# A change to a kernel

A Trainium2 kernel in raw Bass. Each change is traced through the code before it is run; then its result is given, and at the end why.

## The inputs

From the reference program:

~~~python
kernel_name = 'mk_adaln_d2_jaxref_r8_ab4df4'
~~~

The reference program's inputs, by name, type and shape:

~~~text
L0_attn_x: float32 [4, 1024, 128]
L0_attn_Wi: float32 [512, 128]
L0_attn_conv_w: float32 [256, 1, 4]
L0_attn_conv_b: float32 [256]
L0_attn_Wx: float32 [96, 256]
L0_attn_Wdt: float32 [256, 64]
L0_attn_bdt: float32 [256]
L0_attn_A_log: float32 [256, 16]
L0_attn_Dp: float32 [256]
L0_attn_Wo: float32 [128, 256]
L0_ffn_router_w: float32 [8, 128]
L0_ffn_w_gate: float32 [8, 256, 128]
L0_ffn_w_up: float32 [8, 256, 128]
L0_ffn_w_down: float32 [8, 128, 256]
L0_c: float32 [4, 128]
L0_wmod: float32 [128, 768]
L1_attn_W_in: float32 [128, 772]
L1_attn_conv_w: float32 [512, 4]
L1_attn_conv_b: float32 [512]
L1_attn_dt_bias: float32 [4]
L1_attn_A_log: float32 [4]
L1_attn_D: float32 [4]
L1_attn_rms_w: float32 [256]
L1_attn_W_out: float32 [256, 128]
L1_attn_ln_g: float32 [128]
L1_attn_ln_b: float32 [128]
L1_ffn_gate_w: float32 [8, 128]
L1_ffn_gate_b: float32 [8]
L1_ffn_expert_bias: float32 [8]
L1_ffn_w1: float32 [8, 128, 512]
L1_ffn_b1: float32 [8, 512]
L1_ffn_w2: float32 [8, 512, 128]
L1_ffn_b2: float32 [8, 128]
L1_c: float32 [4, 128]
L1_wmod: float32 [128, 768]
~~~

## The kernel

This version passes the check below. Parts that the changes do not touch are left out, as marked.

~~~python
from contextlib import ExitStack
import concourse.bass as bass
from concourse import mybir
ALU = mybir.AluOpType
ACT = mybir.ActivationFunctionType
F32 = mybir.dt.float32
BF16 = mybir.dt.bfloat16
F16 = mybir.dt.float16
AX = mybir.AxisListType.X
P = 128
NBATCH = 4
SEQ = 1024
TOKENS = NBATCH * SEQ
TILES = TOKENS // P
BT = SEQ // P
COL = 512
NCOL = SEQ // COL
TAPS = 4
PAD = TAPS - 1
EPS = 1e-5
JITTER = 0.01
D_IN = 256
HALVES = D_IN // P
N0 = 16
RANK = 64
F0 = 256
NE = 8
D_STATE = 128
HEADS = 4
HD = D_IN // HEADS
F1 = 512
CHOICES = (2, 1)
SLOTS = tuple(c * TILES + NE for c in CHOICES)
ROW_NORMS = ((0, 1), (1, 0), (1, 1))
WIDTH = (3 * F0, 2 * F1 + F1 // P + P)
LATE = (144, 176)
class Memory:
    pass
SORTED_SEMS = ("copied turned turn_read up_done act_done ht_done out_done out_read fetched0 fetched1 fetched2 "
               "fetched3 fetched4 fetched5 fetched6 fetched7 stored0 stored1")
ROUTE_SEMS = "step chosen_done counted marked taken split spot_step"
def mamba(nc, a, m):
    UNITS = 2 * N0
    TOTAL = NBATCH * UNITS
    BS, CS, BUS, HS, DS, XS = 4, 5, 5, 6, 5, 3
    LEAD = 3
    on_pool = lambda g: g % UNITS % 4 == 2
    vector_products = [0]
    pool_products = [0]
# ... lines 50 to 57 stand in the diff
    half_of = lambda g: g % UNITS // N0
    kept_by_pool = lambda g: half_of(g) == 0 and on_pool(g)
    kept_by_act = lambda g: half_of(g) == 0 and not on_pool(g)
    act_kept, pool_kept = [0], [0]
    for g in range(TOTAL):
        act_kept.append(act_kept[-1] + (2 if kept_by_act(g) else 0))
        pool_kept.append(pool_kept[-1] + (1 if kept_by_pool(g) else 0))
# ... lines 65 to 71 stand in the diff
    SCALED = FIRST_MOMENTS + 2
    TAPPED = SCALED + TAPS
    DIAGONAL = TAPPED + HALVES
    OTHER_MOMENTS = DIAGONAL + TILES - BT + 6
    SHIFTED = OTHER_MOMENTS + 1
    MODULATED = SHIFTED + 7
    SILU_C, FIRST_ROOT, DECAY0, OTHER_ROOT, DECAY1 = 1, 3, 4, 6, 7
    def pieces(b, s):
        out = []
        if b == 0:
            if s == FIRST_MOD:
                out += [("columns", 0, 0)]
            if s == FIRST_LOW:
                out += [("low", 0, 1)]
            if FIRST_V <= s < FIRST_V + HALVES:
                out += [("v", 0, HALVES + s - FIRST_V)]
# ... lines 88 to 98 stand in the diff
                out += [("v", b + 1, s - V)]
        if b > 0 and s in TURN:
            out += [("hat", b - 1, TURN.index(s))]
        return out
    early_keys = [("turn", 0, 0), ("x", 0, 0), ("x", 0, 1), ("turn", 0, 1), ("low", 0, 0), ("v", 0, 0), ("v", 0, 1),
                  ("turn", 1, 0), ("turn", 1, 1), ("x", 0, 2), ("x", 0, 3), ("mod", 0, 0), ("mod", 0, 1), ("mod", 0, 2)]
    place, placed = {}, {}
    for key in early_keys:
        place[key] = len(place)
    for b in range(NBATCH):
        for s in range(UNITS):
            placed[b, s] = len(place)
            for key in pieces(b, s):
                place[key] = len(place)
    read = lambda *key: place[key] + 1
    with ExitStack() as ctx:
        sb = lambda name, shape, dt=F32: ctx.enter_context(nc.sbuf_tensor("ma_" + name, shape, dt))
        sem = lambda name: m.kept.enter_context(nc.semaphore("ma_" + name))
        y_ps = ctx.enter_context(nc.psum_tensor("y_ps", [P, HALVES, COL], F32))
        decay = [ctx.enter_context(nc.psum_tensor(f"decay_ps{i}", [P, COL], F32)) for i in range(DS)]
        piece = ctx.enter_context(nc.psum_tensor("piece_ps", [P, COL], F32))
        x_at = [sb(f"xp{i}", [P, HALVES, COL]) for i in range(XS)]
        xp = lambda b, c: x_at[(NCOL * b + c) % XS]
        sz = sb("sz", [P, HALVES, SEQ])
        delta = [sb(f"delta{r}", [P, HALVES, SEQ]) for r in range(2)]
        u = [sb(f"u{r}", [P, HALVES, SEQ]) for r in range(2)]
        low = sb("low", [RANK + 2 * N0, SEQ])
        row_b = [sb(f"row_b{i}", [P, COL]) for i in range(BS)]
        row_c = [sb(f"row_c{i}", [P, COL]) for i in range(CS)]
        bu = [sb(f"bu{i}", [P, HALVES, COL]) for i in range(BUS)]
        h = [sb(f"h{i}", [P, HALVES, COL]) for i in range(HS)]
        carry = sb("carry", [P, HALVES, N0])
        cT, scT = sb("cT", [P, 2, NBATCH]), sb("scT", [P, 2, NBATCH])
        dp0, rms = sb("dp0", [P, HALVES]), sb("rms", [P, HALVES])
        wo = sb("wo", [P, NBATCH, HALVES, P])
        hat = sb("hat", [P, BT, P])
        mean, var, shift = (sb(n, [P, BT]) for n in ("mean", "var", "shift"))
        rows = [nc.dram_tensor(f"bc_rows{b}", (2 * N0, SEQ), F32).ap() for b in range(NBATCH)]
        first_x, mod_loaded, taps_loaded, x_loaded, rest_loaded = (
            sem(n) for n in "first_x mod_loaded taps_loaded x_loaded rest_loaded".split())
        mod_done, prep, act_prep, pool_prep, xn_done, rows_moved = (
            sem(n) for n in "mod_done prep act_prep pool_prep xn_done rows_moved".split())
        (piece_done, piece_read, silu_done, z_silu_done, soft_step, ln_done, delta_done, u_done, stored, bu_done,
         decay_done, scan_done, product_done, pool_product_done, acc_done, yg_done, out_done, x_done, wo_done,
         counted, chain, var_log, rstd_done, shift_done, hat_done, logits_done, logits_read, modulated, act_carry,
         pool_carry) = (
            sem(n) for n in ("piece_done piece_read silu_done z_silu_done soft_step ln_done delta_done u_done stored "
                             "bu_done decay_done scan_done product_done pool_product_done acc_done yg_done out_done "
                             "x_done wo_done counted chain var_log rstd_done shift_done hat_done logits_done "
                             "logits_read modulated act_carry pool_carry").split())
        loaded_b = [sem(f"loaded_b{i}") for i in range(BS)]
        loaded_c = [sem(f"loaded_c{i}") for i in range(CS)]
        block = ctx.enter_context(nc.Block())
        col = lambda c: slice(c * COL, (c + 1) * COL)
        both = lambda row: row[:].unsqueeze(1).broadcast_to([P, HALVES, COL])
        flat = lambda t: t[:].rearrange("p j t -> p (j t)")
        cw0, cw1 = (flat(delta[1])[:, i * TAPS * D_IN:(i + 1) * TAPS * D_IN].rearrange("p (k d) -> p k d", k=TAPS)
                    for i in range(2))
        wmod = [flat(u[1])[:, l * 6 * P:(l + 1) * 6 * P] for l in range(2)]
        win0, wout_raw = (flat(u[1])[:, 12 * P + i * D_IN:12 * P + (i + 1) * D_IN] for i in range(2))
        wout_raw = wout_raw.rearrange("p (j n) -> p j n", j=HALVES)
        modulation = m.gate[0:NBATCH].rearrange("b l g n d -> b (l g n) d")[:, 0:BLOCKS + 2, :]
        by_layer = modulation[:, 0:BLOCKS, :].rearrange("b (l j) d -> b l j d", l=2)
        ln_rows = m.lng_gate[0:NBATCH, 0:2, :]
        size = m.lnb_gate[0:NBATCH].rearrange("b (l g) d -> b l g d", l=2)
        xn = [h[0], h[HS - 1]]
        xn = [t[:].rearrange("p j (t d) -> p (j t) d", d=P) for t in xn]
        mean0, rstd0, tmp0, shift0 = m.weight[:, 0, :], m.weight[:, 1, :], m.mx[0][:, 0, :], m.mx[0][:, 1, :]
        first_banks = {("turn", 0, 0): (y_ps[:, 0, :], None), ("x", 0, 0): (decay[0][:], None),
                       ("x", 0, 1): (decay[1][:], None), ("turn", 0, 1): (decay[2][:], None),
                       ("low", 0, 0): (decay[3][:], None), ("v", 0, 0): (decay[4][:], None),
                       ("v", 0, 1): (piece[:], None), ("turn", 1, 0): (y_ps[:, 0, :], ("turn", 0, 0)),
                       ("turn", 1, 1): (y_ps[:, 1, :], None), ("x", 0, 2): (piece[:], ("v", 0, 1)),
                       ("x", 0, 3): (y_ps[:, 0, :], ("turn", 1, 0)), ("mod", 0, 0): (y_ps[:, 1, :], ("turn", 1, 1)),
                       ("mod", 0, 1): (piece[:], ("x", 0, 2)), ("mod", 0, 2): (y_ps[:, 0, :], ("x", 0, 3))}
        last_use = [("x", 0, 0), ("x", 0, 1), ("turn", 0, 1), ("low", 0, 0), ("v", 0, 0)]
        bank_of = lambda key: first_banks[key][0] if key in first_banks else piece[:]
        @block.sync
        def _(sp):
            def store(b):
                sp.wait_ge(piece_read, read("low", b, NCOL - 1))
                sp.dma_start(rows[b], low[RANK:RANK + 2 * N0, :]).then_inc(stored, 16)
            def store_half(c):
                sp.wait_ge(piece_read, read("low", 0, c))
# ... lines 183 to 201 left out
            def store_rows(b):
                sp.wait_ge(modulated, 2 * b + 2)
                sp.dma_start(m.xs[0][b * SEQ:(b + 1) * SEQ, :].rearrange("(t p) d -> p t d", p=P), hat[:]
# ... lines 205 to 292 left out
        def _(pe):
# ... lines 294 to 298 left out
            def wait_x(b, c):
                if b + c == 0:
                    pe.wait_ge(piece_read, read("x", 0, 1))
                else:
                    pe.wait_ge(silu_done, 2 * b + c)
# ... lines 304 to 309 left out
            def make(key, bank):
# ... lines 311 to 323 left out
                elif kind == "x":
                    j, c = halves[i]
                    pe.wait_ge(piece_read, read("turn", b, c))
# ... lines 327 to 330 left out
                elif kind == "low":
                    wait_x(b, i)
                    for j in range(HALVES):
                        mm = pe.matmul(bank[0:RANK + 2 * N0, :], m.wx[:, j, :], xp(b, i)[:, j, :], start=(j == 0),
                                       stop=(j == 1))
                elif kind == "v":
                    j, c = halves[i]
                    pe.wait_ge(piece_read, read("low", b, c))
                    mm = pe.matmul(bank, m.wdt0[:, j * P:(j + 1) * P], low[0:RANK, col(c)], start=True, stop=True)
                elif kind == "columns":
                    mm = columns(bank, 1)
                elif i == 1:
                    for l in range(2):
                        mm = pe.matmul(bank[0:NBATCH, l * 2 * P:(l + 1) * 2 * P], scT[:, l, :], wmod[l][:, COL:6 * P],
                                       start=True, stop=True)
                else:
                    l = i // 2
                    mm = pe.matmul(bank[0:NBATCH, :], scT[:, l, :], wmod[l][:, 0:COL], start=True, stop=True)
                mm.then_inc(piece_done, 1)
            def skip(b, c):
                if b + c > 0:
                    pe.wait_ge(yg_done, 2 * b + c)
                else:
                    pe.wait_ge(piece_read, read("mod", 0, 2))
                    pe.wait_ge(prep, DIAGONAL)
                wait_x(b, c)
                for j in range(HALVES):
                    pe.matmul(y_ps[:, j, :], m.diagD0[:, j, :], xp(b, c)[:, j, :], start=True, stop=True)
            def add_state(g):
                if g % N0 == 0:
                    skip(g // UNITS, half_of(g))
                for j in range(HALVES):
                    if on_pool(g):
                        pe.wait_ge(pool_product_done, pool_products[g + 1])
                    else:
                        pe.wait_ge(product_done, vector_products[g] + j + 1)
                    mm = pe.matmul(y_ps[:, j, :], m.ident[:], h[g % HS][:, j, :], start=False, stop=True,
                                   skip_group_check=True)
                mm.then_inc(acc_done, 1)
            def project_out(b, c):
                if b + c == 0:
                    pe.wait_ge(wo_done, NBATCH)
                pe.wait_ge(yg_done, 2 * b + c + 1)
                if c == 0:
                    pe.wait_ge(piece_read, placed[b, OUT[0]])
                elif b == 0:
                    pe.wait_ge(piece_read, placed[1, OUT[1]])
                else:
                    pe.wait_ge(logits_read, b)
                for t in range(COL // P):
                    tok = slice(c * COL + t * P, c * COL + (t + 1) * P)
                    for j in range(HALVES):
                        mm = pe.matmul(piece[:, t * P:(t + 1) * P], sz[:, j, tok], wo[:, b, j, :], start=(j == 0),
                                       stop=(j == 1))
                mm.then_inc(out_done, 1)
            def logits(b):
                pe.wait_ge(piece_read, read("hat", b, 1))
                for t in range(BT):
                    mm = pe.matmul(piece[:, t * NE:(t + 1) * NE], m.hT[:, b, PAD + t * P:PAD + (t + 1) * P], m.router[:],
                                   start=True, stop=True)
                mm.then_inc(logits_done, 1)
            pe.wait_ge(prep, CLEARED + 1)
            for _ in range(WARM):
                pe.matmul(piece[:, 0:P], m.ones[:], m.ones[:], start=True, stop=True)
            pe.wait_ge(act_prep, SILU_C)
            pe.wait_ge(mod_loaded, 48)
            columns(y_ps[:, 1, :], 0).then_inc(mod_done, 1)
            for key in early_keys:
                bank, before = first_banks[key]
                if before is not None:
                    pe.wait_ge(piece_read, read(*before))
                if key == ("x", 0, 0):
                    pe.wait_ge(prep, CLEARED)
                    pe.wait_ge(prep, TAPPED)
                if key == ("turn", 1, 1):
                    pe.wait_ge(prep, SCALED)
                if key == ("low", 0, 0):
                    pe.wait_ge(taps_loaded, 16 * 8)
                if key == ("mod", 0, 0):
                    pe.wait_ge(rest_loaded, 16 * 13)
                make(key, bank)
            for b in range(NBATCH):
                for s in range(UNITS):
                    if s == OUT[0]:
                        project_out(b, 0)
                    if b > 0 and s == OUT[1]:
# ... lines 417 to 423 stand in the diff
                        make(key, piece[:])
                    if b > 0 and s == LOGITS:
                        logits(b - 1)
                    if b * UNITS + s >= 2:
                        add_state(b * UNITS + s - 2)
            add_state(TOTAL - 2)
            add_state(TOTAL - 1)
            project_out(NBATCH - 1, 1)
        @block.scalar
        def _(act):
            def soften(b, c):
                r = b % 2
                act.wait_ge(piece_read, read("v", b, 2 * c + 1))
                act.activation(u[r][:, :, col(c)], u[r][:, :, col(c)], ACT.Exp, scale=-1.0).then_inc(soft_step, 1)
            def soften_log(b, c):
                r = b % 2
                act.wait_ge(soft_step, 2 * b + c + 1)
                act.activation(u[r][:, :, col(c)], u[r][:, :, col(c)], ACT.Ln, bias=1.0).then_inc(ln_done, 1)
            def read_piece(key):
                kind, b, i = key
                bank = bank_of(key)
                act.wait_ge(piece_done, place[key] + 1)
                if kind in ("turn", "hat"):
                    sub = int(kind == "hat")
                    ins = act.activation(m.hT[:, b, PAD + i * COL:PAD + (i + 1) * COL], bank, ACT.Identity,
# ... lines 449 to 456 stand in the diff
                    j, c = halves[i]
                    ins = act.activation(sz[:, j, col(c)], bank, ACT.Copy)
                elif kind == "low":
                    if b > 0:
                        act.wait_ge(stored, 16 * (b + 1))
                    ins = act.activation(low[:, col(i)], bank[0:RANK + 2 * N0, :], ACT.Copy)
                elif kind == "v":
                    j, c = halves[i]
                    r = b % 2
                    if b == 1:
                        act.wait_ge(pool_prep, 10)
                    if b > 1:
                        act.wait_ge(bu_done, (b - 1) * UNITS)
                    act.activation(delta[r][:, j, col(c)], bank, ACT.Relu, bias=m.bdt0[:, j:j + 1])
                    ins = act.activation(u[r][:, j, col(c)], bank, ACT.Abs, bias=m.bdt0[:, j:j + 1])
                elif kind == "columns":
                    columns = bank[:, 0:4 * NBATCH].rearrange("p (g j b) -> p g j b", g=2, j=2)
                    act.activation(m.shift[:, 1], columns[:, :, 0, :], ACT.Copy)
                    ins = act.activation(m.scale[:, 1], columns[:, :, 1, :], ACT.Identity, bias=1.0)
                elif i == 1:
                    two = bank[0:NBATCH, :].rearrange("b (l n d) -> b l n d", l=2, n=2)
                    act.activation(modulation[:, 4:6, :], two[:, 0], ACT.Copy)
                    ins = act.activation(modulation[:, 10:12, :], two[:, 1], ACT.Copy)
                else:
                    l = i // 2
                    ins = act.activation(modulation[:, 6 * l:6 * l + 4, :],
                                         bank[0:NBATCH, :].rearrange("b (n d) -> b n d", n=4), ACT.Copy)
                ins.then_inc(piece_read, 1)
            def state_decay(g, j):
                b, c, n = g // UNITS, half_of(g), g % N0
                s = 2 * g + j
                if n == 0 and j == 0:
                    act.wait_ge(delta_done, 2 * b + c + 1)
                if s == 0:
                    act.wait_ge(pool_prep, 1)
                if s < DS:
                    act.wait_ge(piece_read, read(*last_use[s]))
                else:
                    before, side = (s - DS) // 2, (s - DS) % 2
                    if on_pool(before):
                        act.wait_ge(scan_done, s - DS + 1)
                    else:
                        act.wait_ge(product_done, vector_products[before] + side + 1)
                    if kept_by_act(before):
                        act.activation(carry[:, side, before % N0:before % N0 + 1], decay[s % DS][:, COL - 1:COL], ACT.Copy
                                       ).then_inc(act_carry, 1)
                        act.wait_ge(act_carry, act_kept[before] + side + 1)
                act.activation(decay[s % DS][:], delta[b % 2][:, j, col(c)], ACT.Exp, scale=m.negA0[:, j, n:n + 1]
                               ).then_inc(decay_done, 1)
            def root(b):
                act.wait_ge(chain, CHAIN * (b + 1))
                act.activation(var[:], var[:], ACT.Ln).then_inc(var_log, 1)
                act.wait_ge(var_log, b + 1)
                act.activation(var[:], var[:], ACT.Exp, scale=-0.5).then_inc(rstd_done, 1)
            def make_hat(b, t):
                if t == 0:
                    act.wait_ge(shift_done, b + 1)
                    if b > 0:
                        act.wait_ge(m.rows_stored, 16 * b)
                    else:
                        act.wait_ge(piece_done, read("turn", 3, 1))
                act.activation(hat[:, t, :], m.X[:, b * BT + t, :], ACT.Identity, bias=shift[:, t:t + 1],
                               scale=var[:, t:t + 1]).then_inc(hat_done, 1)
            def make_first_hat(b, t):
                if t == 0:
                    act.wait_ge(prep, SHIFTED)
                    if b == 3:
                        act.wait_ge(piece_done, read("turn", 2, 1))
                tile = b * BT + t
                act.activation(hat[:, t, :], m.X[:, tile, :], ACT.Identity, bias=shift0[:, tile:tile + 1],
                               scale=rstd0[:, tile:tile + 1]).then_inc(hat_done, 1)
            def first_root(i, tiles):
                act.wait_ge(prep, (FIRST_MOMENTS, OTHER_MOMENTS)[i])
                act.activation(rstd0[:, tiles], rstd0[:, tiles], ACT.Ln).then_inc(act_prep, 1)
                act.wait_ge(act_prep, (FIRST_ROOT, OTHER_ROOT)[i] - 1)
                act.activation(rstd0[:, tiles], rstd0[:, tiles], ACT.Exp, scale=-0.5).then_inc(act_prep, 1)
            act.wait_ge(mod_loaded, 48)
            act.activation(scT[:], cT[:], ACT.Silu).then_inc(act_prep, 1)
            act.preload_act_table_set("natural_log_exp_and_others")
            first_root(0, slice(0, BT))
            act.preload_act_table(ACT.Silu)
            act.wait_ge(prep, SCALED)
            for key in early_keys[:4]:
                if key == ("x", 0, 0):
                    act.wait_ge(taps_loaded, 16 * 8)
                read_piece(key)
            act.preload_act_table_set("natural_log_exp_and_others")
            read_piece(("low", 0, 0))
            act.activation(m.negA0[:], m.negA0[:], ACT.Exp).then_inc(act_prep, 1)
            first_root(1, slice(BT, TILES))
            for key in early_keys[5:7]:
                read_piece(key)
            soften(0, 0)
            soften_log(0, 0)
            for key in early_keys[7:9]:
                read_piece(key)
            for j in range(HALVES):
                state_decay(0, j)
            read_piece(("x", 0, 2))
            for j in range(HALVES):
                state_decay(1, j)
            for key in early_keys[10:]:
                read_piece(key)
            act.wait_ge(piece_read, read("x", 0, 3))
            xs = xp(0, 1)
            act.activation(xs[:], xs[:], ACT.Silu).then_inc(silu_done, 1)
            act.preload_act_table_set("natural_log_exp_and_others")
            for b in range(NBATCH):
                more = b + 1 < NBATCH
                for s in range(UNITS):
# ... lines 567 to 575 stand in the diff
                        make_hat(b - 1, 2 * (s - HAT))
                        make_hat(b - 1, 2 * (s - HAT) + 1)
                    for n in FIRST_HAT:
                        if b == 0 and FIRST_HAT[n] <= s < FIRST_HAT[n] + BT // 2:
                            make_first_hat(n, 2 * (s - FIRST_HAT[n]))
# ... lines 581 to 592 stand in the diff
                            act.activation(z, z, ACT.Silu).then_inc(z_silu_done, 1)
                        act.preload_act_table_set("natural_log_exp_and_others")
                    if b == 0 and s == ROWS:
                        act.wait_ge(rest_loaded, 16 * 13)
                        act.activation(m.negA1[:], m.negA1[:], ACT.Exp).then_inc(act_prep, 1)
                    if b == 0 and s == FIRST_SOFT:
                        soften(0, 1)
                    if b == 0 and s == FIRST_SOFT + 1:
                        soften_log(0, 1)
                    if more and s == SOFT:
                        for c in range(NCOL):
                            soften(b + 1, c)
                    if more and SOFT < s <= SOFT + 2:
                        soften_log(b + 1, s - SOFT - 1)
        @block.gpsimd
        def _(pool):
            def make_u(b, c):
                r = b % 2
                pool.wait_ge(delta_done, 2 * b + c + 1)
                pool.tensor_tensor(u[r][:, :, col(c)], delta[r][:, :, col(c)], xp(b, c)[:], ALU.mult).then_inc(u_done, 1)
            def make_bu(g):
                b, c = g // UNITS, half_of(g)
                pool.wait_ge(loaded_b[g % BS], 16 * (g // BS + 1))
                pool.wait_ge(u_done, 2 * b + c + 1)
                if g >= BUS:
                    pool.wait_ge(scan_done, 2 * (g - BUS) + 2)
                pool.tensor_tensor(bu[g % BUS][:], u[b % 2][:, :, col(c)], both(row_b[g % BS]), ALU.mult).then_inc(bu_done, 1)
            def times_c(g):
                n = g % N0
                pool.wait_ge(loaded_c[g % CS], 16 * (g // CS + 1))
                pool.wait_ge(scan_done, 2 * g + 2)
                hs = h[g % HS]
                if kept_by_pool(g):
                    pool.tensor_copy(carry[:, :, n:n + 1], hs[:, :, COL - 1:COL]).then_inc(pool_carry, 1)
                    pool.wait_ge(pool_carry, pool_kept[g + 1])
                pool.tensor_tensor(hs[:], hs[:], both(row_c[g % CS]), ALU.mult).then_inc(pool_product_done, 1)
            def moments(b):
                tiles = slice(b * BT, (b + 1) * BT)
                even, odd = m.stats[:, tiles, 1], m.stats[:, tiles, 4]
                pool.wait_ge(counted, BT * (b + 1))
                if b > 0:
                    pool.wait_ge(hat_done, BT * (b + 2))
                before = CHAIN * b
                pool.tensor_tensor(shift[:], even, odd, ALU.subtract).then_inc(chain, 1)
                pool.tensor_tensor(mean[:], even, odd, ALU.add).then_inc(chain, 1)
                pool.tensor_tensor(var[:], m.stats[:, tiles, 2], m.stats[:, tiles, 5], ALU.add).then_inc(chain, 1)
                pool.wait_ge(chain, before + 3)
                pool.tensor_scalar(mean[:], mean[:], -0.5, None, ALU.mult).then_inc(chain, 1)
                pool.tensor_tensor(shift[:], shift[:], shift[:], ALU.mult).then_inc(chain, 1)
                pool.tensor_scalar(var[:], var[:], 4.0 / P, None, ALU.mult).then_inc(chain, 1)
                pool.wait_ge(chain, before + 6)
                pool.tensor_tensor(var[:], var[:], shift[:], ALU.add).then_inc(chain, 1)
                pool.wait_ge(chain, before + 7)
                pool.tensor_scalar(var[:], var[:], 0.25, EPS, ALU.mult, ALU.add).then_inc(chain, 1)
            def make_shift(b):
                pool.wait_ge(rstd_done, b + 1)
                pool.tensor_tensor(shift[:], mean[:], var[:], ALU.mult).then_inc(shift_done, 1)
            def modulate(b, i):
                row, op = ((m.scale_row, ALU.mult), (m.shift_row, ALU.add))[i]
                if i == 0:
                    pool.wait_ge(piece_done, read("hat", b, 1))
                else:
                    pool.wait_ge(modulated, 2 * b + 1)
                pool.tensor_tensor(hat[:], hat[:], row[:, 0, b, :].unsqueeze(1).broadcast_to([P, BT, P]), op
                                   ).then_inc(modulated, 1)
            def prepare_layer1(i):
                if i == 0:
                    pool.wait_ge(rest_loaded, 16 * 13)
                if i < TAPS:
                    pool.tensor_tensor(m.wc1[:, i, :], m.win1[:, 0:D_IN], cw1[:, i, :], ALU.mult).then_inc(pool_prep, 1)
                elif i < TAPS + HALVES:
                    j = i - TAPS
                    pool.tensor_scalar(m.wout1[:, j, :], wout_raw[:, j, :], rms[:, j:j + 1], None, ALU.mult
                                       ).then_inc(pool_prep, 1)
                else:
                    pool.tensor_scalar(m.count128[:], m.count[:, 0:TILES], float(P), None, ALU.mult).then_inc(pool_prep, 1)
                    pool.tensor_tensor(m.gb1[:, 0, :], m.gb1[:, 0, :], m.gb1[:, 1, :], ALU.add).then_inc(pool_prep, 1)
                    pool.wait_ge(act_prep, DECAY1)
                    pool.tensor_scalar(m.negA1[:], m.negA1[:], -1.0, None, ALU.mult).then_inc(pool_prep, 1)
            pool.wait_ge(act_prep, DECAY0)
# ... lines 673 to 675 left out
            for g in range(TOTAL):
# ... lines 677 to 681 left out
                if b + 1 < NBATCH and U <= s < U + 2:
                    make_u(b + 1, s - U)
# ... lines 684 to 697 left out
        def _(dve):
# ... lines 699 to 716 left out
            def times_c(g, j):
# ... lines 718 to 721 left out
                elif g in (0, HS - 1):
                    dve.wait_ge(piece_done, read("turn", min(g, 1), 1))
# ... lines 724 to 734 left out
            def add_out(b, q):
                dve.wait_ge(out_done, 2 * b + q + 1)
                xs = m.X[:, b * BT + 4 * q:b * BT + 4 * q + 4, :]
                dve.tensor_tensor(xs, xs, piece[:].rearrange("p (t d) -> p t d", t=4), ALU.add).then_inc(x_done, 1)
# ... lines 739 to 768 left out
            def modulate_rows(i):
                gates = by_layer[:, :, 2:6:3, :]
                settle()
                if i == 0:
                    dve.wait_ge(piece_read, read("mod", 0, 2))
# ... lines 774 to 819 left out
            dve.tensor_tensor(u[0][:, :, col(0)], delta[0][:, :, col(0)], xp(0, 0)[:], ALU.mult).then_inc(u_done, 1)
            for b in range(NBATCH):
                more = b + 1 < NBATCH
                for s in range(UNITS):
# ... lines 824 to 830 left out
                    for c in range(NCOL):
                        of = b - c
                        if of >= 0:
                            if s == GATE[c]:
                                gate(of, c)
                            if s == OUT[c] + 1:
                                add_out(of, c)
                            if COUNT[c] <= s < COUNT[c] + COL // P:
                                count(of * BT + c * (COL // P) + s - COUNT[c])
# ... lines 840 to 847 left out
                    if more and SUM <= s < SUM + 2:
                        make_delta(b + 1, s - SUM)
# ... lines 850 to 855 left out
def route(nc, a, m, layer):
# ... lines 857 to 865 left out
    with ExitStack() as ctx:
# ... lines 867 to 906 left out
        def _(pe):
# ... lines 908 to 923 left out
            for k in range(choices):
                for t in range(TILES):
                    if t % MARK == 0:
                        g = (k * TILES + t) // MARK
                        pe.wait_ge(marked, marks + own_marks(g + 1))
                        if g in by_act:
                            pe.wait_ge(spot_step, act_marks + 2 * by_act.index(g) + 2)
# ... lines 931 to 1058 left out
        def _(sp):
            if layer == 0:
# ... lines 1061 to 1066 left out
                sp.dma_start(m.xs[0][LAST * SEQ:, :].rearrange("(t p) d -> p t d", p=P), hat[:]).then_inc(m.rows_stored, 16)
# ... lines 1068 to 1073 left out
def sorted_experts(nc, m, layer):
# ... lines 1075 to 1078 left out
    GROUP, READ = 4, 8
    ROWS, WS, HS = 8, 7, 3
    tag = f"s{layer}_"
    with ExitStack() as ctx:
# ... lines 1083 to 1099 left out
        def _(pool):
            pool.wait_ge(m.rows_stored, 16 * NBATCH * (layer + 1))
            for s in range(slots):
                if s >= ROWS:
                    pool.wait_ge(turned, base + s - ROWS + 1)
                pool.indirect_dma_start(rows[s % ROWS][:], None, m.xs[layer], bass.IndirectOffsetOnAxis(
# ... lines 1106 to 1138 left out
        def _(act):
# ... lines 1140 to 1144 left out
            def activate(s):
                act.wait_ge(up_done, base + s + 1)
                if layer == 0:
                    if s >= 2:
                        act.wait_ge(ht_done, base + s - 1)
                    act.activation(act_g[s % 2][:], up_ps[s % 2][:, 0:F0], ACT.Silu).then_inc(act_done, 1)
# ... lines 1151 to 1216 left out
        fetched, before = m.rows_fetched, m.fetches
# ... lines 1218 to 1244 left out
def middle(nc, m):
# ... lines 1246 to 1250 left out
    SILU = 6
    CS = 3
    valid = lambda b: 0 <= b < NBATCH
    def pieces(b, s):
        n = b + 1
        out = []
        if s == 0 and valid(b - 2):
            out += [("n11", b - 2, 0), ("n11", b - 2, 1)]
        if s == 5 and valid(b + 2):
            out += [("n10", b + 2, 0), ("n10", b + 2, 1)]
        if s >= 6 and valid(b + 2):
            out += [("raw", b + 2, 2, s - 6), ("raw", b + 2, 3, s - 6)]
        if valid(n):
            if s < 4:
                out += [("x", n, s // 2, s % 2)]
            elif s < 6:
                out += [("z", n, s - 4, 0), ("z", n, s - 4, 1)]
        return out
    place = {}
    for b in ROUNDS:
        for s in range(BT):
            for key in pieces(b, s):
                place[key] = len(place)
    read = lambda *key: place[key] + 1
# ... lines 1275 to 1277 left out
    with ExitStack() as ctx:
# ... lines 1279 to 1296 left out
        xdt, xdd, S = (two(n, [P, HEADS, HD]) for n in ("xdt", "xdd", "S"))
# ... lines 1298 to 1312 left out
        names = ("piece_done piece_read silu_done conv_step combined small hats_done n10_var n10_rstd n10_xn "
# ... lines 1314 to 1318 left out
        (piece_done, piece_read, silu_done, conv_step, combined, small, hats_done, n10_var, n10_rstd, n10_xn,
# ... lines 1320 to 1339 left out
        def _(sp):
# ... lines 1341 to 1355 left out
            def store_normed(n):
                sp.wait_ge(modulated11, 2 * n + 2)
                sp.dma_start(m.xs[1][n * SEQ:(n + 1) * SEQ, :].rearrange("(t p) d -> p t d", p=P),
# ... lines 1359 to 1369 left out
        def _(pool):
# ... lines 1371 to 1377 left out
            def modulate(n, sub, i, turned, done):
                row, op = ((m.scale_row, ALU.mult), (m.shift_row, ALU.add))[i]
                which = ROW_NORMS.index((1, sub))
# ... lines 1381 to 1402 left out
            for b in ROUNDS:
                sent = 0
                for s in range(BT):
# ... lines 1406 to 1414 left out
                    if s == 7 and valid(b + 2):
                        modulate(b + 2, 0, 0, read("n10", b + 2, 1), modulated10)
                    if s == 0 and valid(b + 1):
                        modulate(b + 1, 0, 1, read("n10", b + 1, 1), modulated10)
                    if s == 3 and valid(b):
                        add_bias(b)
                    if s in (1, 2) and valid(b - 2):
                        modulate(b - 2, 1, s - 1, read("n11", b - 2, 1), modulated11)
        @block.tensor
        def _(pe):
            def piece(key):
                i = place[key]
                bank = pre[i % 2]
                wait(pe, piece_read, i - 1)
# ... lines 1429 to 1434 left out
                else:
                    j, c = key[2:]
                    pe.wait_ge(piece_read, read("n10", n, 1))
# ... lines 1438 to 1444 left out
            def time_steps(n):
                pe.wait_ge(piece_read, read("n10", n, 1))
# ... lines 1447 to 1457 left out
            def logits(n):
                pe.wait_ge(piece_read, read("n11", n, 1))
# ... lines 1460 to 1463 left out
            def overlap(T):
                b = T // BT
                pe.wait_ge(silu_done, SILU * b + 2)
                pe.matmul(g_ps, xbc[b % 2][2][:, tok(T)], xbc[b % 2][3][:, tok(T)], start=True, stop=True
                          ).then_inc(g_done, 1)
            def turn(T):
                b, t = divmod(T, BT)
                pe.wait_ge(silu_done, SILU * b + 4)
# ... lines 1472 to 1523 left out
            for b in ROUNDS:
                for s in range(BT):
# ... lines 1526 to 1543 left out
                    for key in pieces(b, s):
# ... lines 1545 to 1548 left out
        def _(act):
            def read_piece(key):
                i = place[key]
                bank = pre[i % 2]
                kind, n = key[:2]
                act.wait_ge(piece_done, i + 1)
                if kind in ("n10", "n11"):
                    sub, r = int(kind == "n11"), key[2]
                    ins = act.activation(m.hT[:, n, PAD + r * COL:PAD + (r + 1) * COL], bank[:], ACT.Identity,
                                         bias=m.shift[:, 1, sub, n:n + 1], scale=m.scale[:, 1, sub, n:n + 1])
                else:
                    j, c = key[2:]
                    if kind == "raw":
                        wait(act, conv_step, n * 2 * TAPS)
                    dst = (raw[j - 2][:, PAD + c * COL:PAD + (c + 1) * COL] if kind == "raw" else
                           xbc[n % 2][j][:, col(c)] if kind == "x" else sz[n % 2][:, j, col(c)])
                    ins = act.activation(dst, bank[:], ACT.Copy)
                ins.then_inc(piece_read, 1)
# ... lines 1567 to 1587 left out
            def enter(n):
                act.wait_ge(piece_read, read("x", n, 1, 1))
                act.wait_ge(conv_step, (n + 1) * 2 * TAPS)
                for j in (2, 3, 0, 1):
                    xs = xbc[n % 2][j]
                    act.activation(xs[:], xs[:], ACT.Silu, bias=m.cb1[:, j:j + 1]).then_inc(silu_done, 1)
                act.preload_act_table_set("natural_log_exp_and_others")
            def gate(n):
                act.wait_ge(piece_read, read("z", n, 1, 1))
                for j in range(HALVES):
                    z = sz[n % 2][:, j, :]
                    act.activation(z, z, ACT.Silu).then_inc(silu_done, 1)
                act.preload_act_table_set("natural_log_exp_and_others")
# ... lines 1601 to 1627 left out
            act.preload_act_table_set("natural_log_exp_and_others")
# ... lines 1629 to 1631 left out
            for b in ROUNDS:
                for s in range(BT):
# ... lines 1634 to 1641 left out
                    for key in pieces(b, s):
                        read_piece(key)
# ... lines 1644 to 1665 left out
        def _(dve):
# ... lines 1667 to 1708 left out
            def convolve(n, k):
                for q, j in enumerate(CONV):
                    src, dst, tap = raw[q][:, k:k + SEQ], xbc[n % 2][j], m.tap1[:, j, k:k + 1]
                    if k == 0:
                        dve.wait_ge(piece_read, read("raw", n, j, 1))
# ... lines 1714 to 1769 left out
            def gate(T):
# ... lines 1771 to 1776 left out
                dve.wait_ge(silu_done, SILU * b + 6)
# ... lines 1778 to 1886 left out
def build(nc, a, out):
    with ExitStack() as ctx:
# ... lines 1889 to 1931 left out
        m.xs = [nc.dram_tensor(f"xs{layer}", (TOKENS, P), F32).ap() for layer in range(2)]
# ... lines 1933 to 2024 left out
~~~

## The check

Each version is built for the chip and then run in the instruction-level simulator with its race detector on. The run must end, and the outputs must be finite and agree with the reference within bounds. A version can fail by a data race, a semaphore race, a deadlock, NaN or inf, wrong values, a read of memory that it has not written, or a refusal by the build. The simulator fills memory that was never written with NaN and refuses most reads of bytes that still belong to an earlier tile. The race detector takes semaphore waits and drains, with what follows from them, as order. Queue order serves between TensorE's matmuls and transposes, except in the row-tile case below; on another engine it does not order a compute instruction's write after an earlier compute instruction's read, whatever the distance. It also counts as data races, when nothing orders them, two engines on one PSUM bank and 32-partition quadrant, reads included; two matmuls from different row tiles of one tiling mode into one bank and quadrant; and two Pool instructions in which different Q7 cores both read or both write the same 16 partitions, the cores being counted from each operand's start partition. A wait on an engine's compute instruction covers its earlier compute instructions. Most reads of SBUF or PSUM bytes last written under another tensor's name are refused, padding included.

## Change 1, to the kernel above

~~~diff
--- before.py
+++ after.py
@@ -50,8 +50,9 @@
     for g in range(TOTAL):
         vector_products.append(vector_products[-1] + (0 if on_pool(g) else 2))
         pool_products.append(pool_products[-1] + (1 if on_pool(g) else 0))
-    Z, XP, SILU, LOW, V, SOFT, SUM, U = 4, 8, 13, 15, 17, 22, 24, 26
-    GATE, OUT, COUNT = (17, 1), (22, 2), (24, 5)
+    Z, XP = (5, 6, 8, 11), (4, 7, 10, 13)
+    Z_SILU, X_SILU, LOW, V, SOFT, SUM, U = 12, 14, 16, 18, 23, 25, 27
+    GATE, OUT, COUNT = (18, 1), (22, 2), (24, 5)
     MOMENTS, ROOT, SHIFT, HAT, TURN, LOGITS, MODULATE = 14, 15, 16, 25, (27, 29), 31, 30
     CHAIN = 8
     halves = [(j, c) for c in range(NCOL) for j in range(HALVES)]
@@ -65,7 +66,7 @@
     FIRST_LOW, FIRST_V, FIRST_SOFT, FIRST_SUM, FIRST_U = 1, 2, 5, 7, 8
     WARM = 14
     FIRST_HAT = {2: 9, 3: 17}
-    FIRST_TURN = {2: 13, 3: 24}
+    FIRST_TURN = {2: 14, 3: 24}
     ROWS, STORE_ROWS, LOAD_ROWS, WEIGH_OUT, FIRST_MOD, LAYER1 = 3, 11, 13, 18, 12, 4
     BLOCKS = 12
     CLEARED, FIRST_MOMENTS = 1, 2 + BT + 6
@@ -88,11 +89,11 @@
             for n in FIRST_TURN:
                 if FIRST_TURN[n] <= s < FIRST_TURN[n] + 2:
                     out += [("turn", n, s - FIRST_TURN[n])]
-        if Z <= s < Z + 4:
-            out += [("z", b, s - Z)]
+        if s in Z:
+            out += [("z", b, Z.index(s))]
         if b + 1 < NBATCH:
-            if XP <= s < XP + 4:
-                out += [("x", b + 1, s - XP)]
+            if s in XP:
+                out += [("x", b + 1, XP.index(s))]
             if LOW <= s < LOW + 2:
                 out += [("low", b + 1, s - LOW)]
             if V <= s < V + 4:
@@ -417,7 +418,7 @@
                         project_out(b - 1, 1)
                     for key in pieces(b, s):
                         pe.wait_ge(piece_read, place[key])
-                        if s == Z and b > 0:
+                        if b > 0 and s == (XP[0] if b + 1 < NBATCH else Z[0]):
                             pe.wait_ge(x_done, 2 * (b - 1) + 2)
                         if s in (FIRST_TURN[3], TURN[0]):
                             pe.wait_ge(x_done, 2 * b + 1)
@@ -449,8 +450,8 @@
                                          bias=m.shift[:, 0, sub, b:b + 1], scale=m.scale[:, 0, sub, b:b + 1])
                 elif kind == "x":
                     j, c = halves[i]
-                    if b > 0:
-                        act.wait_ge(u_done, 2 * (b - 1) + 2)
+                    if 2 * b + c >= XS:
+                        act.wait_ge(u_done, 2 * b + c - XS + 1)
                     ins = act.activation(xp(b, c)[:, j, :], bank, ACT.Identity if b + c > 0 else ACT.Silu,
                                          bias=m.cb0[:, j:j + 1])
                 elif kind == "z":
@@ -567,9 +568,6 @@
                     g = b * UNITS + s
                     if 1 < g + 1 < TOTAL:
                         state_decay(g + 1, 0)
-                    if s > 0:
-                        for key in pieces(b, s - 1):
-                            read_piece(key)
                     if b > 0 and s == ROOT:
                         root(b - 1)
                     if b > 0 and HAT <= s < HAT + BT // 2:
@@ -581,12 +579,16 @@
                             make_first_hat(n, 2 * (s - FIRST_HAT[n]) + 1)
                     if 1 < g + 1 < TOTAL:
                         state_decay(g + 1, 1)
-                    if s == SILU:
-                        if more:
-                            act.wait_ge(piece_read, read("x", b + 1, 3))
-                            for c in range(NCOL):
-                                xs = xp(b + 1, c)
-                                act.activation(xs[:], xs[:], ACT.Silu).then_inc(silu_done, 1)
+                    if s > 0:
+                        for key in pieces(b, s - 1):
+                            read_piece(key)
+                    if more and s == X_SILU:
+                        act.wait_ge(piece_read, read("x", b + 1, 3))
+                        for c in range(NCOL):
+                            xs = xp(b + 1, c)
+                            act.activation(xs[:], xs[:], ACT.Silu).then_inc(silu_done, 1)
+                        act.preload_act_table_set("natural_log_exp_and_others")
+                    if s == Z_SILU:
                         act.wait_ge(piece_read, read("z", b, 3))
                         for c in range(NCOL):
                             z = sz[:, :, col(c)]
~~~

### Trace

**Step 1. The hunks.**
- H1: `Z, XP` become tuples (5,6,8,11) and (4,7,10,13). `SILU` splits into `Z_SILU`=12 and `X_SILU`=14. LOW 16, V 18, SOFT 23, SUM 25, U 27, and `GATE[0]` 18.
- H2: `FIRST_TURN[2]` goes from 13 to 14.
- H3: `pieces` uses membership and `.index`, which sets `place`, `placed` and the counts on `piece_done` and `piece_read`.
- H4: the PE wait on `x_done` guarding bank `piece` moves to the batch's first piece.
- H5: the ACT write of `xp(b, c)` waits for a smaller `u_done` count, and for none when 2b+c < 3.
- H6 and H7: ACT reads pieces after `state_decay(g + 1, 1)`. The Silu passes over x and z are separated, and the x pass gets its own table preload.

**Step 2. The piece sequence.**
Batch 0: low at 1; v at 2 and 3; x0 at 4; z0 and z1 at 5 and 6; x1 at 7; z2 at 8; x2 at 10; z3 at 11; columns at 12; x3 at 13; turn 2 at 14 and 15; low at 16 and 17; v at 18 to 21; turn 3 at 24 and 25. Batches 1 and 2 have the same x, z, low and v, plus hat at 27 and 29. Batch 3 has z and hat only. `TURN` ends at 29, so nothing falls at s=31 and the ACT read of `pieces(b, s - 1)` for s > 0 loses none. Each key appears once, and PE and ACT walk the same list, so counts and order agree.

**Step 3. Is bank `piece` overwritten before DVE adds it?**
`project_out(b-1, 1)` runs at s=2 and `add_out` at DVE step 3. The next piece is x0 at s=4 for b=1,2 and z0 at s=5 for b=3. The expression `XP[0] if b + 1 < NBATCH else Z[0]` picks 4,4,5, and the wait is 2(b-1)+2 = 2b, both halves of batch b-1. For the first half, `project_out(b, 0)` at s=22 waits for `placed[b, 22]`. The last v is at 21, so it is counted. The next pieces are at 24 (b=0) or 27, both under `x_done >= 2 * b + 1`. `project_out(0, 1)` waits for `placed[1, 2]`, which is all of batch 0. These orders hold.

**Step 4. Is an x slot overwritten while it is still read?**
Chunk k=2b+c uses slot k%3 and replaces chunk k-3. The wait is k-2, exactly the count once u of chunk k-3 is finished.
- k=2 (1,0): slot 2, with no earlier xp chunk; no printed line aliases `x_at[2]`.
- k=3 (1,1): slot 0, wait 1, the DVE product on `xp(0, 0)`.
- k=4 (2,0): wait 2. k=7 (3,1): wait 5, chunk (2,0).

PE also reads chunk k-3 in `skip`. For c=1 the target replaces `xp(b-1, 0)`, whose skip is issued at step 2 of that batch, while x2 is issued at step 10. For c=0 the replaced chunk's skip came at step 18 one batch earlier. ACT waits for `piece_done` of the x piece, and the Trainium skill ("TensorE: Matmul & The Clock Gate") says matmuls complete in program order, so both skips and the low matmuls are finished. The write is ordered after both kinds of reader.

**Step 5. Can different increments meet `u_done >= 1`?**
DVE increments first and Pool second. Pool's `make_u(0, 1)` waits for `delta_done` 2. That DVE delta is at FIRST_SUM inside the loop, after DVE's printed `u_done` instruction, and that wait covers earlier DVE work. Pool's increment cannot arrive first.

**Step 6. Silu passes.**
z3 is made at 11 and read at ACT step 12. The read now stands above `if s == Z_SILU`, and the wait `read("z", b, 3)` is met. x3 is made at 13 and read at step 14 before the x pass, whose wait `read("x", b + 1, 3)` covers all four x writes. Silu counts stay (0,1)=1, (1,0)=2, (1,1)=3, which `wait_x` expects; low follows at 16. The preload stays under the z branch for batch 3, and the x branch has its own. Root at 15 uses Ln and Exp after that preload.
The sz writes at ACT steps 6 to 12 follow `project_out(b-1, 1)` at PE step 2, and gate(b-1, 1) is before that through `yg_done`.

**Step 7. Does reading pieces later make a cycle?**
`state_decay(g + 1, 1)` has index 2g+3, so `before` is g-1, side 0. It needs the scan or product of g-1. Middle trip s=18: PE makes v0 after low1 is read at ACT step 18, which needs product 17. DVE's gate(b, 0) at step 18 needs add_state 15, in PE step 17. That step makes low1 after low0 is read at ACT step 17, which needs product 16. The exact place of DVE's products is left out; with a lag of at most one step, product 16 comes by step 17 and the gate is not in its path. The gate's move from 17 to 18 matches this.
At s=22, v3's read needs product 21, ahead of DVE's `add_out` at 23. At s=4, PE waits for DVE step 3, which needs PE step 2 only. No printed wait closes a cycle.

**Step 8. The first trips.**
At ACT step 2, the read of low(0,1) now follows `state_decay(3, 1)`, index 7, `before`=1: product 1. Earlier `state_decay(3, 0)` already required product 0. `store_half(1)` on SP waits for that read, so rows b1 and c1 must be issued before it. SP's order is left out; LEAD=3 suggests several rows go first, but that stays unproved. v3 is read at step 4, before `soften(0, 1)` at 5.

**Step 9. Shifted tails.**
v3 is read at step 22 and SOFT is 23; logs at 24 and 25; deltas at 25 and 26; u on Pool at 27 and 28. ACT first needs the new delta at s=31. Pool's bu(32) would come at s=29 with a lead of 3, after u at 27; that lead is also unseen. The v write to u[1] and delta[1] waits for `pool_prep` 10 or `bu_done`, unchanged. wmod's last reader, columns at 12, precedes v at 18 on PE.

**Step 10. hat.**
First hats for batch 2 are written at 9 to 12 and turned at 14 and 15. Batch 3's first hat at 17 waits for `piece_done` of turn(2,1), made at PE step 15. hat(b-1,0) at 27 uses tiles made at 25 and 26. Steps stay in order.

**Step 11. Weighing.**
No race or wrong value follows from the printed lines. The riskiest new access is the early write of `xp(b+1, 1)` over `xp(b, 0)`, closed by `act.wait_ge(u_done, 2 * b + c - XS + 1)` together with `act.wait_ge(piece_done, place[key] + 1)`. The remaining risk is a startup hang through unseen SP order. The forecast is a pass.

Verdict before the run: it passes the check (chance of passing: 84 in 100).

### Result

The version passed the check.

## Why change 1 passed

A near version failed with a data race:

~~~text
PsumBankConflict: PSUM bank conflict (core 0): DVE READ(piece_ps) and the earlier PE WRITE(piece_ps) both use PSUM bank 7, partitions 0-31, and nothing orders them: the earlier instruction is PE instruction #204 and engine DVE is only synchronized with PE instructions through #198.
Prior Instruction I-1099 :  PE Matmult out=[dt.float32@piece_ps_set:[[512, 128], [1, 512]]] in=[dt.float32@hT_set+2057:[[4108, 128], [1, 512]], dt.float32@wc0_set+768:[[1024, 128], [1, 128]]] start_tensor_calc=False stop_tensor_calc=True tile_size=(128, 128) tile_position=(0, 0)  update:S[ma_piece_done]++1
[cut]
~~~

From that version to this one:

~~~diff
--- before.py
+++ after.py
@@ -53,5 +53,5 @@
     Z, XP = (5, 6, 8, 11), (4, 7, 10, 13)
     Z_SILU, X_SILU, LOW, V, SOFT, SUM, U = 12, 14, 16, 18, 23, 25, 27
-    GATE, OUT, COUNT = (18, 2), (22, 3), (24, 5)
+    GATE, OUT, COUNT = (18, 1), (22, 2), (24, 5)
     MOMENTS, ROOT, SHIFT, HAT, TURN, LOGITS, MODULATE = 14, 15, 16, 25, (27, 29), 31, 30
     CHAIN = 8
@@ -419,5 +419,5 @@
                     for key in pieces(b, s):
                         pe.wait_ge(piece_read, place[key])
-                        if s == Z[0] and b > 0:
+                        if b > 0 and s == (XP[0] if b + 1 < NBATCH else Z[0]):
                             pe.wait_ge(x_done, 2 * (b - 1) + 2)
                         if s in (FIRST_TURN[3], TURN[0]):
~~~

The easiest place to break is bank `piece_ps`. `project_out(b - 1, 1)` fills it, DVE's `add_out` reads it, and the next `make` overwrites it. The new schedule puts the first x piece at `s=4`, ahead of the first z piece at 5.

`pe.wait_ge(x_done, 2 * (b - 1) + 2)` must therefore precede that x matmul. The condition `s == (XP[0] if b + 1 < NBATCH else Z[0])` picks 4 for batches 1 and 2, and 5 for batch 3, which has no x pieces.

The near version tested `s == Z[0] and b > 0`, so x0 at 4 had no wait for DVE. The message shows it: PE `Matmult` #204 writes `piece_ps` from `hT_set` and `wc0_set`, the operands of an x piece, and DVE's read of bank 7 is synchronized only through #198. The reader is likely `add_out`, since the message does not print its instruction.

The deciding rule is in the check and on the PSUM page: two engines on one bank and quadrant need an order, reads included. PE's `piece_read` wait covers ACT's earlier reads of pieces and does not cover this DVE read. The wait on `x_done` at the batch's first piece does.

The other early write, over an x slot, is held by the `u_done` wait for its u reader and by `piece_done` for PE's skip.

On a chip. No chip run of this version is shown, and a pass in the simulator leaves that open.

The trace in hindsight. The forecast was right. Step 3 decided it: it recounted the first pieces as 4, 4, 5 and the wait as 2b. The near run's fault is exactly that wait one piece late. Step 3 did not spell out that `project_out(b, 1)` for b above 0 waits on `logits_read`.

Steps 5, 7, 8 and 9 leaned on left-out lines: DVE's delta and product positions, SP's row order and Pool's lead. The pass settles the startup hang of step 8 and the lead of step 9 for the simulator only. Step 11 named the x slot as the riskiest access; the bank wait of step 3 is the one that a run has shown to break.

To carry over. When a schedule change makes another piece the first to use a shared PSUM bank, check for every batch, the last included, that the wait for the other engine's read stands before that new first piece.
